# A change to a kernel

A Trainium2 kernel in raw Bass. Each change is traced through the code before it is run; then its result is given, and at the end why.

## The inputs

The reference program's inputs, by name, type and shape:

~~~text
x: float32 [625, 1024]
src: int32 [10625]
dst: int32 [10625]
edge_type_8: int32 [10625]
edge_weight: float32 [10625]
L0_gnn_W: float32 [1024, 1024]
L0_mix_Wq: float32 [1024, 1024]
L0_mix_Wk: float32 [1024, 1024]
L0_mix_Wv: float32 [1024, 1024]
L0_mix_proj: float32 [1024, 256]
L0_ffn_router_w: float32 [1024, 16]
L0_ffn_router_b: float32 [16]
L0_ffn_w_gate: float32 [16, 1024, 1408]
L0_ffn_w_up: float32 [16, 1024, 1408]
L0_ffn_w_down: float32 [16, 1408, 1024]
L0_ffn_sw_gate: float32 [1024, 1408]
L0_ffn_sw_up: float32 [1024, 1408]
L0_ffn_sw_down: float32 [1408, 1024]
L1_gnn_weight: float32 [8, 1024, 1024]
L1_gnn_root: float32 [1024, 1024]
L1_gnn_bias: float32 [1024]
L1_gnn_w_gate: float32 [2048, 1024]
L1_gnn_b_gate: float32 [1024]
L1_mix_Wqkv: float32 [1024, 3072]
L1_mix_bqkv: float32 [3072]
L1_mix_Wout: float32 [1024, 1024]
L1_mix_bout: float32 [1024]
L1_mix_omega: float32 [64, 256]
L1_ffn_w_router: float32 [1024, 8]
L1_ffn_w1: float32 [8, 1024, 64]
L1_ffn_w3: float32 [8, 1024, 64]
L1_ffn_w2: float32 [8, 64, 1024]
L1_ffn_ws1: float32 [1024, 64]
L1_ffn_ws3: float32 [1024, 64]
L1_ffn_ws2: float32 [64, 1024]
~~~

## The kernel

This version passes the check below. Parts that the changes do not touch are left out, as marked.

~~~python
import concourse.bass as bass
from concourse import mybir
ALU = mybir.AluOpType
ACT = mybir.ActivationFunctionType
F32 = mybir.dt.float32
F32R = mybir.dt.float32r
BF16 = mybir.dt.bfloat16
I32 = mybir.dt.int32
U32 = mybir.dt.uint32
U16 = mybir.dt.uint16
I16 = mybir.dt.int16
AX = mybir.AxisListType.X
N, D, T, TP = 625, 1024, 5, 125
NT, H = 628, 314
KD = D // 128
EC = 85
# ... lines 17 to 32 left out
    def __init__(self, nc, name, step=1):
        self.name, self.sem, self.step, self.n, self.at = name, nc.alloc_semaphore(name), step, 0, {}
    def up(self, *keys):
        self.n += self.step
        for k in keys:
            self.at[k] = self.n
        return self.sem, self.step
# ... lines 40 to 50 left out
    def wait_ge(self, sig, *key):
        v = sig.n if not key else sig.at.get(key[0], 0) if self.counting else sig.at[key[0]]
        if v > self.had.get(sig.name, 0):
            self.e.wait_ge(sig.sem, v)
            self.had[sig.name] = v
class Banks:
    def __init__(self, nc):
        self.ps = nc.alloc_psum_tensor("ps", [128, 8, 512], F32)
        self.emptied = [Sig(nc, f"bank{b}_emptied") for b in range(8)]
        self.begin()
    def begin(self):
        self.next, self.held, self.group, self.need, self.outs = 0, set(), {}, {}, {}
# ... lines 63 to 65 left out
        for key, got in self.group.items():
# ... lines 67 to 71 left out
    def take(self, key, n=1, wide=1):
        got, at = [], self.next
        for i in range(8):
            b = (self.next + i) % 8
            if len(got) == n:
                break
            if b in self.held or (wide == 2 and (b % 2 or b + 1 in self.held)):
                continue
            got.append(b)
            at = (b + wide) % 8
        assert len(got) == n, key
        self.next = at
        self.need[key] = [[self.last[b + j] for j in range(wide) if self.last[b + j]] for b in got]
        for i, b in enumerate(got):
            for j in range(wide):
                self.last[b + j] = (self.emptied[b], ("all", key, i))
        self.group[key] = got
        return got
    def before(self, key, i=None):
        return self.need[key][i] if i is not None else [x for y in self.need[key] for x in y]
    def out(self, key, i=0, tag=None):
        self.outs.setdefault((key, i), []).append(tag)
        return self.emptied[self.group[key][i]].sem, 1
    def done(self, key, i=0, tag=None):
        return self.emptied[self.group[key][i]], (key, i, tag)
    def empty(self, key, i=0):
        return self.emptied[self.group[key][i]], ("all", key, i)
    def one(self, b, rows=128, a=0, n=512):
        return self.ps[0:rows, b, a:a + n]
    def two(self, b, rows=slice(0, 128)):
        return self.ps[rows, b:b + 2, 0:H]
    def halves(self, b, rows=128):
        return [self.one(b, rows, 0, H), self.one(b + 1, rows, 0, H)]
def shares(k):
    return [(0, 112), (112, TP)] if k == TP else [(0, k)]
class Chunk:
    def __init__(self, key, src, n, region, keep=None, pool=False, raw=None):
        self.key, self.src, self.n, self.region, self.keep, self.pool, self.raw = key, src, n, region, keep, pool, raw
class Weights:
    def __init__(self, m):
        self.m, self.all, self.of = m, [], {}
    def add(self, key, src, n, region, **how):
        self.of[key] = len(self.all)
        self.all.append(Chunk(key, src, n, region, **how))
    def place(self, raws, rings):
        for r in range(4):
            mine = [c for c in self.all if c.region == r]
            was, held, slot, i = {}, {}, 0, 0
# ... lines 120 to 133 left out
    def due(self, key, done, ahead=None):
# ... lines 135 to 144 left out
    def at(self, name, off, n, dt=F32):
        assert off % 32 == 0 and off + n * (2 if dt in (BF16, U16, I16) else 4) <= self.size, (name, off, n)
        return self.nc.alloc_sbuf_tensor_at(name, [128, n], dt, offset=self.base + off)[:, :]
# ... lines 148 to 155 left out
def tt(e, out, x, y, op):
    return e.tensor_tensor(out, x, y, op)
# ... lines 158 to 161 left out
def lo_of(e, lo, src, hi):
    return e.tensor_tensor(lo, src, hi.bitcast(F32), ALU.subtract)
def rows(ap, k):
    return ap.rearrange("p (t d) -> p t d", t=k)
def two(ap):
    return ap.rearrange("p (i n) -> p i n", i=2)
def W2(a, lo, hi, half):
    return a[lo * 128:hi * 128, half * 512:(half + 1) * 512].rearrange("(k p) c -> p k c", p=128)
class Program:
    def __init__(self, nc, a, out):
        self.nc, self.a, self.out = nc, a, out
        self.memory(nc)
        m = self.m
# ... lines 175 to 181 stand in the diff
        self.ps = Banks(nc)
# ... lines 183 to 190 left out
        self.ident, self.iota = m["cst"][:, 0:128], m["cst"][:, 128:128 + NT]
# ... lines 192 to 194 left out
    def memory(self, nc):
# ... lines 196 to 205 left out
        def at(name, off, n, dt=F32):
            m[name] = M.at(name, off, n, dt)
        def pair(name, off, n):
            at(name + "_h", off, n, F32R)
            at(name + "_l", off + (n * 4 + 31) // 32 * 32, n, F32R)
        R1, R2, R3, U, W = self.oR1, self.oR2, self.oR3, self.oU, self.oW
# ... lines 212 to 262 left out
        places = {("B11", 0): W + 16384, ("B11", 1): W + 20480, ("T1", 0): W + 24576, ("T1", 1): W, ("T2", 0): W + 4096, ("T2", 1): W + 8192,
                  ("T4", 0): W + 12288, ("B12", 0): R3, ("B12", 1): R3 + 4096, ("B22", 0): R3 + 8192, ("B22", 1): U, ("B21", 0): U + 4096,
                  ("B21", 1): U + 8192, ("T4", 1): U + 12288}
        for (n, j), o in places.items():
            at(f"{n}_{j}", o, 1024)
            at(f"{n}_{j}_l", o, 1024, F32R)
# ... lines 269 to 274 stand in the diff
        at("csel1", U, NCB * 128, BF16)
# ... lines 276 to 279 left out
        at("inv", R1 + 40512, T * 8)
# ... lines 281 to 305 left out
        for i, n in enumerate(("zk", "zq")):
            pair(n, U + i * 10048, 2 * NT)
        pair("kp0", R3, 1280)
        pair("qp0", R3 + 10240, 1256)
        pair("va", R3 + 20320, 1280)
        pair("kw0", R3 + 30560, 256)
# ... lines 312 to 319 stand in the diff
            at(f"ol{k}", o + 2528, NT, F32R)
        at("ua", U, T * D)
        at("xnk", R3, T * D)
        at("tb", R3 + 24576, 1024)
        pair("zgp", R3 + 20480, 1024)
        pair("w1p", R3 + 32160, 1024)
# ... lines 326 to 404 left out
    def s(self, name):
        if name not in self.sigs:
            self.sigs[name] = Sig(self.nc, name)
        return self.sigs[name]
    def landed(self, name):
        name = "landed_" + RAWS.get(name, name)
        if name not in self.sigs:
            self.sigs[name] = Sig(self.nc, name, 16)
        return self.sigs[name]
    def weights(self):
        a, m = self.a, self.m
        W = self.W = Weights(m)
# ... lines 417 to 463 left out
        for h in range(2):
            for i in range(4):
                W.add(("rel", 0, h, i), W2(a["rel"][0], 2 * i, 2 * i + 2, h), 1024, 2, pool=(h, i) == (0, 0))
# ... lines 467 to 477 stand in the diff
                    W.add((n, h, i), W2(a[n], 2 * i, 2 * i + 2, h), 1024, 3)
        for h in range(2):
            for part in (1, 0):
                for i in range(4):
                    if (h, part, i) == (1, 0, 3):
                        W.add(("zgate", h, part, i), W2(a["gate"][part], 2 * i, 2 * i + 2, h), 1024, 3, keep=(m["zgp_h"], m["zgp_l"]))
# ... lines 484 to 576 left out
    def sync(self, e):
# ... lines 578 to 583 left out
        e.dma_start(m["bcol"], a["bcol"]).then_inc(*self.landed("bcol").up(0))
        e.dma_start(m["tri"], a["tri"]).then_inc(*self.landed("tri").up(0))
        for c in self.W.all:
# ... lines 587 to 589 left out
            for t in {("Wk", 2): (0, 1, 2), ("Wk", 3): (3,), ("Wk", 4): (4,)}.get(c.key, ()):
                for i, j in shares(TP):
                    e.dma_start(rows(self.x, T)[i:j, t, :], a["x"][t * TP + i:t * TP + j, :]).then_inc(*self.landed(f"x{t}").up(0))
# ... lines 593 to 599 stand in the diff
                q.wait_ge(*self.low(c.raw_over.key))
            elif c.region == 1 and c.raw in ("er0", "er1"):
                q.wait_ge(self.s("aggregated"), T - 1)
            elif c.region == 1:
                q.wait_ge(self.s("product"), self.last0)
                q.wait_ge(*self.low(self.last0))
# ... lines 606 to 612 stand in the diff
        q.wait_ge(*self.ps.done(("w2", 0), T - 1))
        for i, j in shares(TP):
# ... lines 615 to 624 left out
    def a_high(self, q, key, ahead=None):
        for c in self.W.due(key, self.split, ahead):
            q.wait_ge(self.landed(c.raw), c.key)
            self.a_place(q, c)
            q.e.activation(c.hi, c.at, ACT.Copy).then_inc(*self.s("high").up(c.key))
            self.split += 1
    def a_place(self, q, c):
        if c.over:
            q.wait_ge(self.s("product"), c.over.key)
        elif c.key in (("rw1", 0), ("zgate", 1, 0, 3)):
            q.wait_ge(self.s("x_with"), ("bg", T - 1))
# ... lines 636 to 642 stand in the diff
        elif c.region and c.slot:
            q.wait_ge(self.s("product"), self.last0 if c.region == 1 else self.last_es2)
            q.wait_ge(*self.low(self.last0 if c.region == 1 else self.last1))
    def v_low(self, q, key, ahead=None):
        for c in self.W.due(key, self.split, ahead):
            if not c.pool:
                q.wait_ge(self.s("high"), c.key)
                lo, at, hi = c.lo, c.at, c.hi
                if c.key[0] in ("rw", "rw1"):
                    lo, at, hi = (z.rearrange("p (k c) -> p k c", c=128)[:, :, i:i + 16] for z, i in ((c.hi, 16), (c.at, 16), (c.hi, 0)))
                lo_of(q.e, lo, at, hi).then_inc(*self.s("low").up(c.key))
            self.split += 1
# ... lines 655 to 666 left out
        for emptied in self.ps.before(key):
            q.wait_ge(*emptied)
        return self.ps.halves(b)
    def t_trn(self, q, key, name="T"):
        outs = self.t_pair(q, key)
        hi, lo = self.t_chunk(q, key)
        for k in range(KD):
            c = slice(k * 128, (k + 1) * 128)
            ins = mm3(q.e, outs, (hi[:, c], lo[:, c]), self.Tk(k, name), k == 0, k == KD - 1)
        ins.then_inc(*self.s("product").up(key))
    def t_by_block(self, q, name, h, nk, lhs, more=()):
        group = (name, *more, h)
        bs = self.ps.take(group, T)
# ... lines 680 to 689 left out
        group = (name, *more, h)
        if slot:
            self.ps.held, self.ps.next = set(range(8)) - set(self.slot_banks), self.slot_banks[0]
        bs = self.ps.take(group, T)
# ... lines 694 to 717 left out
        self.ps.held = set()
# ... lines 719 to 723 left out
    def v_add_x(self, q, group, h, stats=None):
# ... lines 725 to 745 left out
        self.ps.held = set(self.ps.take("Wk", 4))
# ... lines 747 to 753 left out
        self.ps.held = set()
    def t_feature(self, q, n, o):
        e, m, ps = q.e, self.m, self.ps
        bs = ps.group[n]
# ... lines 758 to 762 left out
        hi, lo = self.t_chunk(q, (n, o))
# ... lines 764 to 769 left out
        e, m, ps = q.e, self.m, self.ps
        tot = scan[0:TP, EC - 1:nb * EC:EC]
        b, = ps.take(("counts", name), 1)
        for emptied in ps.before(("counts", name)):
# ... lines 774 to 869 left out
    def v_ends(self, q, name, nb, size, scan):
        e, m, ps, S = q.e, self.m, self.ps, self.s("sorted")
        nch, end, base, n32, one, had = (m[n][0:TP, i:i + nb] for n, i in (("lg", 0), ("lg", nb), ("pr", 0), ("n32", 0), ("o1", 0), ("o2", 0)))
        group = ("counts", name)
        b = ps.group[group][0]
        before, total = ps.one(b, TP, 0, nb), ps.one(b, TP, 64, nb)
# ... lines 876 to 913 left out
    def v_placed(self, q, name, a, b, base):
        e, m, S = q.e, self.m, self.s("sorted")
        soh, ssc, st = {"weighted": ("wsoh", "wssc", "wst"), "related": ("soh", "ssc", "st1")}[name]
        of = lambda n: m[n][0:TP, a * EC:b * EC].rearrange("p (b c) -> p b c", b=b - a)
# ... lines 918 to 1004 left out
    def t_turn_norm(self, q, L, t):
        e, ps = q.e, self.ps
        buf, _ = self.layernorm_of(L)
        key = ("ln", L, t)
        bs = ps.take(key, 2)
        for emptied in ps.before(key):
# ... lines 1011 to 1054 left out
        ps = self.ps
# ... lines 1056 to 1086 left out
        key = ("ln", L, t)
# ... lines 1088 to 1128 left out
        m, ps = self.m, self.ps
# ... lines 1130 to 1141 left out
        e, m, ps = q.e, self.m, self.ps
# ... lines 1143 to 1177 left out
        bs = ps.take("kv", 4)
        for emptied in ps.before("kv"):
# ... lines 1180 to 1189 left out
        for emptied in ps.before("zs"):
# ... lines 1191 to 1200 left out
        m, ps = self.m, self.ps
        key = ("num", h, t)
        b, = ps.take(key, 1)
        for emptied in ps.before(key):
# ... lines 1205 to 1213 left out
    def a_elu_exp(self, q, piece):
        group, h, _, x0, x1, hi, _ = piece
# ... lines 1216 to 1220 left out
    def a_elu_high(self, q, piece):
        group, h, _, x0, x1, hi, _ = piece
# ... lines 1223 to 1225 left out
        e, m, ps = q.e, self.m, self.ps
# ... lines 1227 to 1264 left out
        group, h, src, x0, x1, hi, lo = piece
        key = (*group, h)
# ... lines 1267 to 1275 left out
        e, ps = q.e, self.ps
        group, h, src, x0, x1, hi, lo = piece
        key = (*group, h)
# ... lines 1279 to 1284 left out
        e, m, ps = q.e, self.m, self.ps
# ... lines 1286 to 1334 left out
        key = ("num", h, t)
# ... lines 1336 to 1340 left out
        e, m, ps = q.e, self.m, self.ps
# ... lines 1342 to 1356 left out
        e, m, ps = q.e, self.m, self.ps
# ... lines 1358 to 1375 left out
        e, m, ps, regs = q.e, self.m, self.ps, self.regs
# ... lines 1377 to 1406 left out
        e, m, ps = q.e, self.m, self.ps
# ... lines 1408 to 1427 left out
        e, m, ps = q.e, self.m, self.ps
# ... lines 1429 to 1447 left out
    def t_route(self, q, R, step):
        e, m, ps = q.e, self.m, self.ps
        if step == 0:
            key = (("rw", "rw1")[R], 0)
            outs = self.t_pair(q, key)
            both, _ = self.t_chunk(q, key)
# ... lines 1454 to 1501 left out
        e, m, ps, S = q.e, self.m, self.ps, self.s("routed")
# ... lines 1503 to 1512 left out
            ins = ts(e, lt, src, m["bcol"][:, 32:33], None, ALU.add) if R == 0 else e.tensor_copy(lt, src)
# ... lines 1514 to 1571 left out
        e, m, ps, S = q.e, self.m, self.ps, self.s("routed")
# ... lines 1573 to 1626 left out
        e, m, ps = q.e, self.m, self.ps
# ... lines 1628 to 1644 left out
        e, m, ps = q.e, self.m, self.ps
# ... lines 1646 to 1695 left out
        ps, xin = self.ps, self.m["xin"]
        bs = ps.take(("enter", x), 2)
        for emptied in ps.before(("enter", x)):
# ... lines 1699 to 1704 left out
        ps = self.ps
        bs = ps.take((n, x), 3)
        for emptied in ps.before((n, x)):
# ... lines 1708 to 1717 left out
        ps = self.ps
        bs = ps.take(("turn", x), 3)
        for emptied in ps.before(("turn", x)):
# ... lines 1721 to 1727 left out
        ps = self.ps
        bs = ps.take(("down", x), 2)
        for emptied in ps.before(("down", x)):
# ... lines 1731 to 1740 left out
        e, m, ps = q.e, self.m, self.ps
# ... lines 1742 to 1788 left out
    def a_entered(self, q, x, j):
        hi, _, src = self.entered(x, j)
# ... lines 1791 to 1797 left out
        hi, lo, src = self.entered(x, j)
# ... lines 1799 to 1804 left out
    def a_turned(self, q, x, j):
        hi, _, src = self.turned(x, j)
# ... lines 1807 to 1811 left out
        hi, lo, src = self.turned(x, j)
# ... lines 1813 to 1825 left out
        e, m, ps = q.e, self.m, self.ps
# ... lines 1827 to 1880 left out
        m, ps = self.m, self.ps
# ... lines 1882 to 1897 left out
    def p_experts(self, q):
# ... lines 1899 to 1918 left out
        for i in range(2 * T):
            if i > 6:
                q.wait_ge(self.s("combined"), i - 7)
            of = bass.IndirectOffsetOnAxis(ap=m["sgi"][0:TP, i:i + 1].bitcast(U32), axis=0)
# ... lines 1923 to 1934 left out
        m, ps = self.m, self.ps
        if slot not in self.summed_at:
# ... lines 1937 to 1939 left out
        key = ("sum", g)
# ... lines 1941 to 1964 left out
        q.e.activation(to, off, ACT.Relu, bias=m["sd"][:, 0:1], scale=-1.0).then_inc(*self.s("row_targets").up(c))
# ... lines 1966 to 1976 left out
        m, ps = self.m, self.ps
# ... lines 1978 to 1987 left out
    def p_rows(self, q):
        e, m = q.e, self.m
        for t in range(T):
            q.wait_ge(self.landed(f"y_{t}"), 7)
        q.wait_ge(self.s("feature_low"), ("q", 7, 1))
        for f, g in shares(TP):
            e.dma_start(m["row"][f:g, :], self.a["brow"][2, f:g, :]).then_inc(*self.landed("row").up("gate"))
        q.wait_ge(self.s("attention_sums"), ("out", 7, 0))
        for c in range(NW):
# ... lines 1997 to 2000 left out
            of = bass.IndirectOffsetOnAxis(ap=m["gidx"][:, c:c + 1].bitcast(U32), axis=0)
            e.indirect_dma_start(m[f"gr{c % NR}"], None, self.d_y[:, :], of).then_inc(*self.landed(f"rows{c % NR}").up(c))
# ... lines 2003 to 2006 left out
    def s_bias(self, q):
        q.wait_ge(self.s("attention_sums"), ("q", 7, 1))
        for t in range(T):
            for f, g in shares(TP):
                q.e.dma_start(self.m["ua"][f:g, t * D:(t + 1) * D], self.a["brow"][0, f:g, :]).then_inc(*self.landed("bias_of_u").up(0))
    def s_store_rows(self, q, r, blocks):
        y = rows(self.m["y"], T)
        for t in blocks:
            for h in range(2):
                q.wait_ge(*self.stored(r, h, t))
            for f, g in shares(TP):
                q.e.dma_start(self.d_y[r * N + t * TP + f:r * N + t * TP + g, :], y[f:g, t, :]).then_inc(*self.landed(f"y_{t}").up(r))
    def stored(self, r, h, t):
# ... lines 2020 to 2025 stand in the diff
            return ps.done(("Z", r), t, "c12") if h else ps.done(("X", r), t)
        return ps.done(("Z", r), t - 2, "c22") if h else ps.done(("Y", r), t - 2, "c21")
    def s_block(self, q, r, n, j):
        i = 2 * (n[1] == "2") + j
        src = W2(self.a["rel"][r], 2 * i, 2 * i + 2, int(n[2]) - 1)
        q.e.dma_start(self.m[f"{n}_{j}"].rearrange("p (k c) -> p k c", k=2), src).then_inc(*self.landed(f"{n}_{j}").up(r))
    def s_blocks(self, q):
        for j, key in ((0, ("rel", 0, 1, 2)), (1, ("rel", 0, 1, 3))):
# ... lines 2034 to 2036 left out
                    self.s_block(q, 1, n, k)
# ... lines 2038 to 2051 stand in the diff
            q.wait_ge(self.s("high"), c.key)
            lo_of(q.e, c.lo, c.at, c.hi).then_inc(*self.s("low_by_gpsimd").up(c.key))
    def t_attention(self, q):
        e, m, ps = q.e, self.m, self.ps
        q.wait_ge(*self.low(("om", 0)))
        self.t_trn(q, ("qkv", 8))
# ... lines 2058 to 2078 stand in the diff
            self.t_values(q, p, 0)
            if p < 7:
                self.t_trn(q, ("qkv", 1 + p))
# ... lines 2082 to 2087 left out
        m, ps = self.m, self.ps
# ... lines 2089 to 2094 left out
    def t_keys(self, q, p, s):
        m, ps = self.m, self.ps
        key = ("k", p, s)
        bs = ps.take(key, 3)
        for emptied in ps.before(key):
# ... lines 2100 to 2104 left out
        ins.then_inc(*self.s("attention_sums").up(key))
    def t_queries(self, q, p, s):
        m, ps = self.m, self.ps
        key = ("q", p, s)
        bs = ps.take(key, 2, 2)
        for emptied in ps.before(key):
# ... lines 2111 to 2115 left out
        ins.then_inc(*self.s("attention_sums").up(key))
    def t_values(self, q, p, s):
        m, ps = self.m, self.ps
        key = ("kv", p, s)
        b, = ps.take(key, 1)
# ... lines 2121 to 2127 stand in the diff
            R = [tuple(m[f"kp{s}_{j}"][0:TP, t * 256:(t + 1) * 256] for j in "hl")]
            ins = mm3(q.e, [ps.one(b, 128, 0, 256)], L, R, t == 0, t == T - 1)
        ins.then_inc(*self.s("attention_sums").up(key))
    def t_turn_values(self, q, p, s):
        ps = self.ps
        key = ("kw", p, s)
        b, = ps.take(key, 1)
        for emptied in ps.before(key):
            q.wait_ge(*emptied)
        q.wait_ge(*ps.done(("kv", p, s)))
        for c2 in range(2):
            ins = q.e.transpose(ps.one(b, 128, c2 * 128, 128), self.m[f"kvf{s}"][:, c2 * 128:(c2 + 1) * 128], self.ident)
        ins.then_inc(*self.s("attention_sums").up(key))
    def t_attend(self, q, p, s):
        m, ps = self.m, self.ps
        key = ("out", p, s)
# ... lines 2144 to 2150 left out
        ins.then_inc(*self.s("attention_sums").up(key))
    def pieces(self, kind, p, s):
        ps = self.ps
# ... lines 2154 to 2162 left out
        e, m, ps = q.e, self.m, self.ps
# ... lines 2164 to 2168 left out
        for i, (c, src) in enumerate(self.pieces(kind, p, s)):
# ... lines 2170 to 2173 left out
        m, ps = self.m, self.ps
# ... lines 2175 to 2180 left out
    def a_z(self, q, nm, p):
        e, m, ps = q.e, self.m, self.ps
        col = (8 if nm == "zk" else 0) + p
        bias = m["bcol"][:, col:col + 1]
# ... lines 2185 to 2187 left out
        q.wait_ge(self.s("product"), ("qkv", col))
        q.wait_ge(self.landed("bcol"), 0)
# ... lines 2190 to 2195 left out
        e.activation(zf[A, 0], ps.two(b, A), ACT.Identity, bias=bias[A]).then_inc(*ps.out(("qkv", col), 0, 0))
        e.activation(zf[B, 0], ps.two(b, A), ACT.Square, bias=bias[A]).then_inc(*ps.out(("qkv", col), 0, 1))
        e.activation(zf[B, 1], ps.two(b, B), ACT.Identity, bias=bias[B]).then_inc(*ps.out(("qkv", col), 0, 2))
        e.activation(zf[A, 1], ps.two(b, B), ACT.Square, bias=bias[B]).then_inc(*ps.out(("qkv", col), 0, 3))
    def v_z(self, q, nm, p):
        e, m, ps = q.e, self.m, self.ps
        col = (8 if nm == "zk" else 0) + p
        et = m["et0" if nm == "zk" else "et1"][:, 0:2 * NT]
        q.wait_ge(*ps.done(("qkv", col), 0, 3))
        if p:
            q.wait_ge(self.s("attention_sums"), (nm[1], p - 1, 1))
# ... lines 2207 to 2209 left out
        lo_of(e, m[nm + "_l"], et, m[nm + "_h"]).then_inc(*self.s("z_low").up((nm, p)))
    def a_attention(self, q):
        e, m, ps = q.e, self.m, self.ps
        self.a_high(q, ("qkv", 8))
        self.a_z(q, "zk", 0)
# ... lines 2215 to 2243 stand in the diff
            self.a_feature(q, "q", p, 1)
            self.a_kvf(q, p, 0)
            self.a_high(q, ("qkv", 1 + p) if p < 7 else ("root", 0, 0))
# ... lines 2247 to 2249 left out
            self.a_kvf(q, p, 1)
# ... lines 2251 to 2260 stand in the diff
        q.e.activation(self.m[f"oh{k}"], self.m["oT"][:, k * NT:(k + 1) * NT], ACT.Copy).then_inc(*self.s("out_high").up(k))
    def v_part(self, q, k):
        q.wait_ge(self.s("out_high"), k)
        lo_of(q.e, self.m[f"ol{k}"], self.m["oT"][:, k * NT:(k + 1) * NT], self.m[f"oh{k}"]).then_inc(*self.s("out_low").up(k))
    def a_kvf(self, q, p, s):
        q.wait_ge(self.s("attention_sums"), ("kv", p, s))
        if p:
            q.wait_ge(self.s("attention_sums"), ("kw", p - 1, s))
        q.e.activation(self.m[f"kvf{s}"], self.ps.one(self.ps.group["kv", p, s][0], 128, 0, 256), ACT.Copy).then_inc(*self.ps.out(("kv", p, s)))
    def a_kw(self, q, p, s):
        q.wait_ge(self.s("attention_sums"), ("kw", p, s))
        if p:
            q.wait_ge(self.s("attention_sums"), ("out", p - 1, s))
        q.e.activation(self.m[f"kw{s}_h"], self.ps.one(self.ps.group["kw", p, s][0], 128, 0, 256), ACT.Copy).then_inc(*self.ps.out(("kw", p, s), 0, "high"))
    def v_kw(self, q, p, s):
        q.wait_ge(*self.ps.done(("kw", p, s), 0, "high"))
        lo_of(q.e, self.m[f"kw{s}_l"], self.ps.one(self.ps.group["kw", p, s][0], 128, 0, 256), self.m[f"kw{s}_h"]).then_inc(*self.ps.out(("kw", p, s), 0, "low"))
    def a_out(self, q, p, s):
        num = (slice(0, 64), slice(64, 128))[s]
        q.wait_ge(self.s("attention_sums"), ("out", p, s))
        q.e.activation(two(self.m["oT"][num, p * NT:(p + 1) * NT]), self.ps.two(self.ps.group["out", p, s][0], num), ACT.Copy).then_inc(*self.ps.out(("out", p, s), 0, "num"))
    def v_out(self, q, p, s):
        num, den = ((slice(0, 64), slice(64, 128)), (slice(64, 128), slice(0, 64)))[s]
        rt = two(self.m["rt"][:, 0:NT])
        q.wait_ge(self.s("attention_sums"), ("out", p, s))
        if p:
            q.wait_ge(self.s("attended"), p - 1)
        ts(q.e, rt[num], self.ps.two(self.ps.group["out", p, s][0], den), 1e-6, None, ALU.add).then_inc(*self.ps.out(("out", p, s), 0, "den"))
    def v_tail(self, q, p):
        m, ps = self.m, self.ps
# ... lines 2291 to 2298 left out
    def v_attention(self, q):
        e, m, ps = q.e, self.m, self.ps
        self.v_low(q, ("qkv", 8))
        self.v_z(q, "zk", 0)
        self.v_low(q, ("qkv", 0))
# ... lines 2304 to 2306 left out
        for i, (j, v) in enumerate((("h", 1.0), ("l", 0.0))):
# ... lines 2308 to 2325 stand in the diff
            self.v_feature(q, "q", p, 1)
            self.v_low(q, ("qkv", 1 + p) if p < 7 else ("root", 0, 0))
# ... lines 2328 to 2333 left out
    def t_relations(self, q):
        first = lambda k, t: self.ps.done(("ln", 2, t), k // 4, "low")
        for h in range(2):
# ... lines 2337 to 2343 stand in the diff
        return lambda k: self.Tt(4 * kh + k, t)
    def mixed(self, n, i, wide=S2):
# ... lines 2346 to 2356 left out
    def block(self, r, s):
# ... lines 2358 to 2362 left out
    def t_blocks(self, q, r):
        ps = self.ps
# ... lines 2365 to 2367 left out
        for s, (n, j) in enumerate(STEPS):
            q.wait_ge(self.s("low"), ("block", r, s))
            if s == 4:
                q.wait_ge(self.s("low"), ("mixed", 2))
            if s == 2:
                q.wait_ge(self.s("low"), ("mixed", 1))
# ... lines 2374 to 2377 left out
            hi, _, lo = self.block(r, s)
            jobs = self.jobs(n)
            steps = [(x, k) for k in range(2) for x in range(len(jobs))] if j == 0 else [(x, k) for x in range(len(jobs)) for k in range(2)]
            for x, k in steps:
# ... lines 2382 to 2391 left out
                if j == 1 and k == 1:
                    ins.then_inc(*self.s("product").up(("block", r, s, x), *([("block", r, s)] if last else [])))
                elif last:
                    ins.then_inc(*self.s("product").up(("block", r, s)))
    def t_counts(self, q):
        m, ps = self.m, self.ps
        bs = ps.take("cnt", 2)
        for emptied in ps.before("cnt"):
# ... lines 2400 to 2405 left out
    def a_relations(self, q):
        for h in range(2):
            for i in range(4):
                self.a_high(q, ("rel", 0, h, i))
# ... lines 2410 to 2412 left out
                    self.a_block_high(q, 1, s)
# ... lines 2414 to 2424 stand in the diff
                if r == 1 and s in (1, 3, 4):
                    self.a_mixed(q, {1: 3, 3: 4, 4: 5}[s])
                self.a_block_leaves(q, r, s)
    def a_mixed(self, q, n):
        q.wait_ge(self.s("mixed"), n)
        q.e.activation(self.m[f"s{n}_h"], self.m[f"s{n}"], ACT.Copy).then_inc(*self.s("high").up(("mixed", n)))
    def v_mixed(self, q, n):
        q.wait_ge(self.s("high"), ("mixed", n))
        if n < 3:
            q.wait_ge(self.s("mixed"), 2 * n)
        lo_of(q.e, self.m[f"s{n}_l"], self.m[f"s{n}"], self.m[f"s{n}_h"]).then_inc(*self.s("low").up(("mixed", n)))
    def a_block_high(self, q, r, s):
        n, j = STEPS[s]
        hi, src, _ = self.block(r, s)
        if n[0] == "B":
            q.wait_ge(self.landed(f"{n}_{j}"), r)
# ... lines 2441 to 2447 left out
        q.e.activation(hi, src, ACT.Copy).then_inc(*self.s("high").up(("block", r, s)))
    def v_block_low(self, q, r, s):
        hi, src, lo = self.block(r, s)
        q.wait_ge(self.s("high"), ("block", r, s))
        lo_of(q.e, lo, src, hi).then_inc(*self.s("low").up(("block", r, s)))
    def v_block_mixed(self, q, r, n, j):
# ... lines 2454 to 2456 left out
        if r > 1:
            q.wait_ge(self.s("product"), ("block", r - 1, STEPS.index((n, j))))
        elif n in ("T1", "T2") and (n, j) != ("T1", 0):
            q.wait_ge(self.s("product"), ("rel", 0, 1, {("T1", 1): 2, ("T2", 0): 2, ("T2", 1): 3}[n, j]))
        elif (n, j) == ("T4", 0):
            q.wait_ge(self.s("product"), ("rel", 0, 1, 3))
        for z in (x, y):
            if z[0] == "B":
                q.wait_ge(self.landed(f"{z}_{j}"), r)
# ... lines 2466 to 2469 left out
        tt(q.e, m[f"{n}_{j}"], m[f"{x}_{j}"], m[f"{y}_{j}"], op).then_inc(*self.s("block_mixed").up((r, n, j)))
    def y_at(self, h, t):
        return self.m["y"][0:TP, t * D + h * 512:t * D + (h + 1) * 512]
    def a_leave(self, q, h, t):
        q.wait_ge(self.s("product"), ("rel", 0, h, "t", t))
        q.e.activation(self.y_at(h, t), self.ps.one(self.ps.group["rel", 0, h][t], TP), ACT.Copy).then_inc(*self.ps.out(("rel", 0, h), t))
    def a_block_leaves(self, q, r, s):
# ... lines 2477 to 2483 stand in the diff
            i = x if g == "Y" else h
            q.wait_ge(self.s("product"), ("block", r, s, x if g == "Y" else 2))
            q.wait_ge(self.landed(f"y_{t}"), r - 1)
# ... lines 2487 to 2492 stand in the diff
        g, tag, had, step, places = sums[s]
        for i, (h, t) in enumerate(places):
            q.wait_ge(self.s("product"), ("block", r, step, i))
# ... lines 2496 to 2501 stand in the diff
                self.v_low(q, ("rel", 0, h, i))
# ... lines 2503 to 2532 left out
        self.v_block_low(q, 1, 1)
# ... lines 2534 to 2544 stand in the diff
                self.v_block_leaves(q, r, s)
# ... lines 2546 to 2549 left out
                        self.v_block_mixed(q, r, "T3", j)
                if r == 1 and s in (1, 3, 4):
# ... lines 2552 to 2558 stand in the diff
        q.e.tensor_scalar(self.m["gtl"], self.m["gtl"], -1.0, None, ALU.mult).then_inc(*self.s("row_weights").up(1))
    def v_edges(self, q, step):
# ... lines 2561 to 2576 left out
        ps = self.ps
# ... lines 2578 to 2581 left out
        e, m, ps = q.e, self.m, self.ps
# ... lines 2583 to 2603 left out
    def p_relations(self, q):
# ... lines 2605 to 2612 left out
        for c in range(NW):
            g = 28 + 2 * c // 3
            q.wait_ge(self.s("low"), ("block", g // NSTEP + 1, g % NSTEP))
            of = bass.IndirectOffsetOnAxis(ap=m["gdst"][:, c:c + 1].bitcast(U32), axis=0)
# ... lines 2617 to 2648 left out
        for b, key, slot in self.blocks():
# ... lines 2650 to 2664 left out
        ps = self.ps
        ahead = 2
        self.ud = self.landed("bias_of_u"), 0
        for b, key, slot in self.blocks():
# ... lines 2669 to 2698 left out
        ps = self.ps
# ... lines 2700 to 2743 left out
        ps = self.ps
        key = ("turned_u", t)
# ... lines 2746 to 2759 left out
    def a_turned_u(self, q, t):
# ... lines 2761 to 2763 left out
        for j in range(2):
            hi, _, src = self.turned_u(t, j)
# ... lines 2766 to 2817 left out
    def p_gate(self, q):
        e, m = q.e, self.m
        tb = m["tb"][0:TP, :]
# ... lines 2821 to 2861 left out
    def a_ffn(self, q):
        e, m, ps = q.e, self.m, self.ps
        self.a_route(q, 1, 0)
        for j in range(NF1):
# ... lines 2866 to 2879 left out
            to, of = (slice(0, 128),) * 2 if j < NF1 - 1 else (slice(64, 128), slice(0, 64))
# ... lines 2881 to 2942 left out
def _arrays(i):
# ... lines 2944 to 2964 left out
    bqkv = f["L1_mix_bqkv"]
# ... lines 2966 to 2972 left out
    w2 = np.concatenate([f["L1_ffn_w2"].reshape(512, D), np.zeros((64, D), np.float32), f["L1_ffn_ws2"]], axis=0)
    r = {
        "x": f["x"], "cst": cst, "tri": tri, "src": f["src"], "dst": f["dst"], "edge_type_8": f["edge_type_8"],
        "edge_weight": f["edge_weight"], "bcol": bc, "om": om2,
        "proj": f["L0_mix_proj"].reshape(2, 4, 128, 256).transpose(0, 2, 1, 3).reshape(2, 128, 1024),
# ... lines 2978 to 2985 stand in the diff
    }
    return {k: np.ascontiguousarray(v) for k, v in r.items()}
# ... lines 2988 to 3001 left out
~~~

## The check

Each version is built for the chip and then run in the instruction-level simulator with its race detector on. The run must end, and the outputs must be finite and agree with the reference within bounds. A version can fail by a data race, a semaphore race, a deadlock, NaN or inf, wrong values, a read of memory that it has not written, or a refusal by the build. The simulator fills memory that was never written with NaN and refuses most reads of bytes that still belong to an earlier tile. The race detector takes semaphore waits and drains, with what follows from them, as order. Queue order serves between TensorE's matmuls and transposes, except in the row-tile case below; on another engine it does not order a compute instruction's write after an earlier compute instruction's read, whatever the distance. It also counts as data races, when nothing orders them, two engines on one PSUM bank and 32-partition quadrant, reads included; two matmuls from different row tiles of one tiling mode into one bank and quadrant; and two Pool instructions in which different Q7 cores both read or both write the same 16 partitions, the cores being counted from each operand's start partition. A wait on an engine's compute instruction covers its earlier compute instructions. Most reads of SBUF or PSUM bytes last written under another tensor's name are refused, padding included.

## Change 1, to the kernel above

~~~diff
--- before.py
+++ after.py
@@ -175,7 +175,7 @@
         self.d_xn = nc.dram_tensor("scr_xn", (TP, T * D), F32).ap()
         self.d_wedges = nc.dram_tensor("scr_wedges", (128 * NW, 4), F32).ap()
         self.d_edges = nc.dram_tensor("scr_edges", (128 * NW, 4), F32).ap()
-        self.d_y = nc.dram_tensor("scr_y", (8 * N, D), F32).ap()
+        self.d_y = nc.dram_tensor("scr_y", (9 * N, D), F32).ap()
         self.d_inv = nc.dram_tensor("scr_inv", (N, 8), F32).ap()
         self.ei = nc.dram_tensor("scr_ei", (E0 * C0 + 2 * N, D), F32).ap()
         self.eo = nc.dram_tensor("scr_eo", (E0 * C0, D), F32).ap()
@@ -269,6 +269,7 @@
         for j in range(2):
             at(f"T3_{j}", places["B12", j], 1024)
             at(f"T3_{j}_l", places["B12", j], 1024, F32R)
+        at("vrow", U + 4096, 1024)
         at("bh0", R3 + 32384, 1024, F32R)
         at("bh2", U + 16384, 1024, F32R)
         at("csel0", R3, NCB * 128, BF16)
@@ -312,8 +313,9 @@
         at("et0", R3 + 32608, 1280)
         at("rt", R3 + 37728, 640)
         at("oT", R1, 8 * NT)
-        pair("kp1", R1 + 20096, 1280)
-        pair("qp1", R1 + 30336, 1256)
+        at("vf", R1 + 17600, 640)
+        pair("kp1", R1 + 20160, 1280)
+        pair("qp1", R1 + 30400, 1256)
         for k in range(KD):
             o = (R1 + 20096 if k < 4 else R3) + (k % 4) * 5056
             at(f"oh{k}", o, NT, F32R)
@@ -467,11 +469,9 @@
         qkv = lambda c: W.add(("qkv", c), a["Wqkv"][c], 1024, 3)
         qkv(8)
         qkv(0)
-        for p in range(8):
-            qkv(16 + p)
-            if p < 7:
-                qkv(9 + p)
-                qkv(1 + p)
+        for p in range(7):
+            qkv(9 + p)
+            qkv(1 + p)
         for n in ("root", "Wout"):
             for h in range(2):
                 for i in range(4):
@@ -593,7 +593,13 @@
             if c.key == ("qkv", 8):
                 self.s_blocks(q)
             if c.key == ("qkv", 9):
-                self.s_store_rows(q, 7, (0, 1, 4, 2, 3))
+                self.s_store_rows(q, 8, (0, 1, 4, 2, 3))
+            if c.key == ("qkv", 1):
+                self.s_values(q, 0)
+            if c.key[0] == "qkv" and c.key[1] > 9:
+                self.s_values(q, c.key[1] - 9)
+            if c.key == ("root", 0, 0):
+                self.s_values(q, 7)
             if c.key == ("root", 1, 0):
                 self.s_bias(q)
             if c.raw_over:
@@ -606,7 +612,7 @@
             elif c.region == 2:
                 q.wait_ge(*self.low(self.last1))
             elif c.region == 3:
-                q.wait_ge(self.s("product"), ("block", 7, 3))
+                q.wait_ge(self.s("product"), ("block", 8, 3))
             dst = c.at.rearrange("p (k c) -> p k c", k=c.src.shape[1]) if len(c.src.shape) == 3 else c.at
             e.dma_start(dst, c.src).then_inc(*self.landed(c.raw).up(c.key))
         ov = self.out.rearrange("(t p) d -> p t d", p=TP)
@@ -636,7 +642,7 @@
         elif c.key == ("w1", 0):
             q.wait_ge(self.s("summed"), (NW - 1, 1))
         elif c.region == 3:
-            q.wait_ge(self.s("product"), ("block", 7, {"ws0": 4, "ws1": 12}[c.slot]))
+            q.wait_ge(self.s("product"), ("block", 8, {"ws0": 4, "ws1": 12}[c.slot]))
         elif c.region == 1 and c.slot != "es2":
             q.wait_ge(self.s("x_plus_xn"), T - 1)
             q.wait_ge(self.landed("placed"), 2 * T - 1)
@@ -2020,6 +2026,8 @@
         ps = self.ps
         if not r:
             return ps.done(("rel", 0, h), t)
+        if r == 8 and (h or t < 2) and t < T - 1:
+            return self.s("mixed"), ("biased", h, t)
         if t == T - 1:
             return ps.done(("V", r), h)
         if t < 2:
@@ -2038,14 +2046,27 @@
             q.wait_ge(*self.low(key))
             self.s_block(q, 1, "B11", j)
         self.s_store_rows(q, 0, range(T))
-        for r in range(1, 8):
+        for r in range(1, 9):
             if r > 1:
                 self.s_store_rows(q, r - 1, (2, 3))
-            if r < 7:
+            if r == 8:
+                q.wait_ge(self.s("product"), ("block", 8, 6))
+                for f, g in shares(TP):
+                    q.e.dma_start(self.m["vrow"][f:g, :], self.a["brow"][3, f:g, :]).then_inc(*self.landed("B21_0").up(9))
+            if r < 8:
                 for s, n, j in ((0, "B11", 0), (1, "B11", 1), (6, "B21", 0), (7, "B12", 0), (8, "B12", 1), (9, "B21", 1), (10, "B22", 0), (11, "B22", 1)):
                     q.wait_ge(self.s("product"), ("block", r, s))
                     self.s_block(q, r + 1, n, j)
                 self.s_store_rows(q, r, (0, 1, 4))
+    def s_values(self, q, p):
+        if p:
+            q.wait_ge(self.s("values_low"), p - 1)
+        else:
+            for t in range(T):
+                q.wait_ge(self.landed(f"y_{t}"), 8)
+        y = self.d_y[8 * N:9 * N, p * 128:(p + 1) * 128].rearrange("(t p) c -> p t c", p=TP)
+        for f, g in shares(TP):
+            q.e.dma_start(self.m["vf"][f:g, :].rearrange("p (t c) -> p t c", t=T), y[f:g]).then_inc(*self.landed("values").up(p))
     def p_low(self, q, key):
         c = self.W.all[self.W.of[key]]
         if c.pool:
@@ -2058,21 +2079,10 @@
         self.t_trn(q, ("qkv", 0))
         for p in range(8):
             self.t_keys(q, p, 0)
-            if not p:
-                self.t_trn(q, ("qkv", 16))
             self.t_queries(q, p, 0)
             if p:
                 self.t_attend(q, p - 1, 1)
-                self.t_trn(q, ("qkv", 16 + p))
             self.t_keys(q, p, 1)
-            bs = ps.take(("v", p), 2)
-            for emptied in ps.before(("v", p)):
-                q.wait_ge(*emptied)
-            q.wait_ge(*ps.done(("qkv", 16 + p)))
-            vf = m["oT"][:, 7 * NT:8 * NT]
-            for t in range(T):
-                ins = e.transpose(ps.one(bs[t // 4], TP, (t % 4) * 128, 128), vf[:, t * TP:(t + 1) * TP], self.ident)
-            ins.then_inc(*self.s("turned_values").up(p))
             if p < 7:
                 self.t_trn(q, ("qkv", 9 + p))
             self.t_queries(q, p, 1)
@@ -2121,7 +2131,7 @@
         for emptied in ps.before(key):
             q.wait_ge(*emptied)
         q.wait_ge(self.s("feature_low"), ("k", p, s))
-        q.wait_ge(*ps.done(("v", p), 1, "low"))
+        q.wait_ge(self.s("values_low"), p)
         q.wait_ge(self.s("halves_of_va"), 1)
         for t in range(T):
             L = tuple(m["va_" + j][0:TP, t * 256 + s * 128:t * 256 + (s + 1) * 128] for j in "hl")
@@ -2215,29 +2225,17 @@
         self.a_high(q, ("qkv", 0))
         self.a_z(q, "zq", 0)
         for t in range(T):
-            q.wait_ge(self.landed(f"y_{t}"), 7)
+            q.wait_ge(self.landed(f"y_{t}"), 8)
         for p in range(8):
+            if p:
+                self.a_values(q, p)
             self.a_feature(q, "k", p, 0)
-            if not p:
-                self.a_high(q, ("qkv", 16))
             self.a_feature(q, "q", p, 0)
             if p:
                 self.a_out(q, p - 1, 1)
-                self.a_high(q, ("qkv", 16 + p))
-            vf = m["oT"][:, 7 * NT:8 * NT]
-            q.wait_ge(self.s("product"), ("qkv", 16 + p))
-            if p:
-                q.wait_ge(self.s("turned_values"), p - 1)
-            e.activation(two(vf), ps.two(ps.group["qkv", 16 + p][0]), ACT.Identity, bias=m["bcol"][:, 40 + p:41 + p]).then_inc(*ps.out(("qkv", 16 + p)))
             self.a_feature(q, "k", p, 1)
-            for i in range(2):
-                hi, _, src = self.va(p, i)
-                q.wait_ge(self.s("turned_values"), p)
-                if p:
-                    q.wait_ge(self.s("attention_sums"), ("kv", p - 1, 1))
-                else:
-                    q.wait_ge(self.s("halves_of_va"), 1)
-                e.activation(hi, src, ACT.Copy).then_inc(*ps.out(("v", p), i, "high"))
+            if not p:
+                self.a_values(q, p)
             if p < 7:
                 self.a_high(q, ("qkv", 9 + p))
                 self.a_z(q, "zk", p + 1)
@@ -2251,10 +2249,21 @@
             self.a_out(q, p, 0)
             self.a_kw(q, p, 1)
         self.a_out(q, 7, 1)
-    def va(self, p, i):
-        ta, tb = ((0, 4), (4, 5))[i]
-        hi, lo = (self.m["va_" + j][0:TP, :].rearrange("p (t z c) -> p t z c", t=T, z=4)[:, ta:tb, 0:4:3, :] for j in "hl")
-        return hi, lo, self.ps.one(self.ps.group["v", p][i], TP, 0, (tb - ta) * 128).rearrange("p (t z c) -> p t z c", t=tb - ta, z=2)
+    def a_values(self, q, p):
+        hi, _, src = self.va(p)
+        q.wait_ge(self.landed("values"), p)
+        if p:
+            q.wait_ge(self.s("attention_sums"), ("kv", p - 1, 1))
+        else:
+            q.wait_ge(self.s("halves_of_va"), 1)
+        q.e.activation(hi, src, ACT.Copy).then_inc(*self.s("values_high").up(p))
+    def v_values(self, q, p):
+        hi, lo, src = self.va(p)
+        q.wait_ge(self.s("values_high"), p)
+        lo_of(q.e, lo, src, hi).then_inc(*self.s("values_low").up(p))
+    def va(self, p):
+        hi, lo = (self.m["va_" + j][0:TP, :].rearrange("p (t z c) -> p t z c", t=T, z=4)[:, :, 0:4:3, :] for j in "hl")
+        return hi, lo, self.m["vf"][0:TP, :].rearrange("p (t z c) -> p t z c", t=T, z=2)
     def a_part(self, q, k):
         q.wait_ge(self.s("attended"), 7)
         q.wait_ge(self.s("attention_sums"), ("out", 7, 1))
@@ -2308,18 +2317,15 @@
             vz = m["va_" + j][0:TP, :].rearrange("p (t z c) -> p t z c", t=T, z=4)
             e.memset(vz[:, :, 1:3, :].bitcast(F32), v).then_inc(*self.s("halves_of_va").up(i))
         for p in range(8):
+            if p:
+                self.v_values(q, p)
             self.v_feature(q, "k", p, 0)
-            if not p:
-                self.v_low(q, ("qkv", 16))
             self.v_feature(q, "q", p, 0)
             if p:
                 self.v_tail(q, p - 1)
-                self.v_low(q, ("qkv", 16 + p))
             self.v_feature(q, "k", p, 1)
-            for i in range(2):
-                hi, lo, src = self.va(p, i)
-                q.wait_ge(*ps.done(("v", p), i, "high"))
-                lo_of(e, lo, src, hi).then_inc(*ps.out(("v", p), i, "low"))
+            if not p:
+                self.v_values(q, p)
             if p < 7:
                 self.v_low(q, ("qkv", 9 + p))
                 self.v_z(q, "zk", p + 1)
@@ -2337,7 +2343,7 @@
             self.t_nat(q, "rel", h, KD, self.Tt, None if h else first, more=(0,))
             if not h:
                 self.t_counts(q)
-        for r in range(1, 8):
+        for r in range(1, 9):
             self.t_blocks(q, r)
         self.ps.next = 6
     def part(self, kh, t):
@@ -2414,11 +2420,11 @@
             for t in range(T):
                 self.a_leave(q, h, t)
         self.a_mixed(q, 2)
-        for r in range(1, 8):
+        for r in range(1, 9):
             for s in range(NSTEP):
                 if s + 2 < NSTEP:
                     self.a_block_high(q, r, s + 2)
-                elif r < 7:
+                elif r < 8:
                     self.a_block_high(q, r + 1, s + 2 - NSTEP)
                 elif s == NSTEP - 2:
                     self.a_high(q, ("qkv", 8), 1)
@@ -2477,7 +2483,7 @@
         ps = self.ps
         copies = {1: ("Y", "p1", [(0, 0), (0, 1)]), 5: ("Y", "u2", [(1, 0), (1, 1)]), 8: ("Y", "u3", [(1, 2), (1, 3)]),
                   9: ("V", None, [(0, 4)]), 11: ("V", None, [(1, 4)]), 13: ("Y", "c21", [(0, 2), (0, 3)])}
-        if s not in copies:
+        if s not in copies or (r == 8 and copies[s][1] in (None, "c21")):
             return
         g, tag, places = copies[s]
         for x, (h, t) in enumerate(places):
@@ -2487,6 +2493,11 @@
             q.e.activation(self.y_at(h, t), ps.one(ps.group[g, r][i], TP), ACT.Copy).then_inc(*ps.out((g, r), i, tag))
     def v_block_leaves(self, q, r, s):
         ps = self.ps
+        for g, n, tag, step, at, (h, t) in ((("V", 0, None, 9, 2, (0, 4)), ("V", 1, None, 11, 2, (1, 4)), ("Y", 0, "c21", 13, 0, (0, 2)), ("Y", 1, "c21", 13, 1, (0, 3))) if r == 8 else ()):
+            if step == s:
+                q.wait_ge(self.s("product"), ("block", r, s, at))
+                q.wait_ge(self.landed(f"y_{t}"), r - 1)
+                self.v_bias(q, h, self.y_at(h, t), ps.one(ps.group[g, r][n], TP)).then_inc(*ps.out((g, r), n, tag))
         sums = {8: ("Z", "c22", "u3", 3, [(1, 2), (1, 3)]), 9: ("X", None, "p1", 9, [(0, 0), (0, 1)]), 11: ("Z", "c12", "u2", 11, [(1, 0), (1, 1)])}
         if s not in sums:
             return
@@ -2496,6 +2507,12 @@
             q.wait_ge(*ps.done(("Y", r), i, had))
             y = self.y_at(h, t)
             tt(q.e, y, ps.one(ps.group[g, r][i], TP), y, ALU.add).then_inc(*ps.out((g, r), i, tag))
+            if r == 8:
+                q.wait_ge(*ps.done((g, r), i, tag))
+                self.v_bias(q, h, y, y).then_inc(*self.s("mixed").up(("biased", h, t)))
+    def v_bias(self, q, h, y, of):
+        q.wait_ge(self.landed("B21_0"), 9)
+        return tt(q.e, y, of, self.m["vrow"][0:TP, h * 512:(h + 1) * 512], ALU.add)
     def v_relations(self, q):
         for h in range(2):
             for i in range(4):
@@ -2534,11 +2551,11 @@
         self.v_mixed(q, 2)
         for j in range(2):
             self.v_block_mixed(q, 1, "T2", j)
-        for r in range(1, 8):
+        for r in range(1, 9):
             for s in range(NSTEP):
                 if s + 2 < NSTEP:
                     self.v_block_low(q, r, s + 2)
-                elif r < 7:
+                elif r < 8:
                     self.v_block_low(q, r + 1, s + 2 - NSTEP)
                 elif s == NSTEP - 2:
                     self.v_low(q, ("qkv", 8), 1)
@@ -2552,7 +2569,7 @@
                     self.v_mixed(q, {1: 3, 3: 4, 4: 5}[s])
                 if r == 1 and s > 4 and s % 2:
                     self.v_counts(q, (s - 5) // 2)
-                if s > 9 and r < 7:
+                if s > 9 and r < 8:
                     self.v_block_mixed(q, r + 1, *(("T1", 0), ("T1", 1), ("T2", 0), ("T2", 1))[s - 10])
         self.v_weights(q)
         q.e.memset(self.m["sd"][:, 0:1], 1.0).then_inc(*self.s("row_weights").up())
@@ -2978,8 +2995,8 @@
         "Wk": cb(f["L0_mix_Wk"]), "Wq": cb(f["L0_mix_Wq"]), "WvT": f["L0_mix_Wv"].T, "W0": f["L0_gnn_W"],
         "rw": twice(f["L0_ffn_router_w"]), "swg": cb(f["L0_ffn_sw_gate"]), "swu": cb(f["L0_ffn_sw_up"]),
         "swd": f["L0_ffn_sw_down"], "wg": f["L0_ffn_w_gate"], "wu": f["L0_ffn_w_up"], "wd": f["L0_ffn_w_down"],
-        "rel": f["L1_gnn_weight"], "root": f["L1_gnn_root"], "gate": f["L1_gnn_w_gate"].reshape(2, D, D),
-        "brow": np.broadcast_to(np.stack([f["L1_gnn_bias"], f["L1_mix_bout"], f["L1_gnn_b_gate"]])[:, None, :], (3, TP, D)),
+        "rel": np.concatenate([f["L1_gnn_weight"], f["L1_mix_Wqkv"][None, :, 2 * D:]], axis=0), "root": f["L1_gnn_root"], "gate": f["L1_gnn_w_gate"].reshape(2, D, D),
+        "brow": np.broadcast_to(np.stack([f["L1_gnn_bias"], f["L1_mix_bout"], f["L1_gnn_b_gate"], bqkv[2 * D:]])[:, None, :], (4, TP, D)),
         "Wqkv": cb(f["L1_mix_Wqkv"]), "Wout": f["L1_mix_Wout"],
         "rw1": twice(f["L1_ffn_w_router"]), "w1": cb(w1), "w3": cb(w3), "w13": cb(w13)[0], "w2": w2,
         "sel": sel,
~~~

### Trace

1. The hunks, in order.
- `scr_y` grows from 8N to 9N rows.
- `vrow` is new at U+4096, on the bytes of `B21_0`.
- `vf` is new at R1+17600 (640 fp32). `kp1` and `qp1` move up 64 bytes.
- Weight chunks `qkv` 16..23 go.
- `sync` stores y round 8, issues `s_values(0..7)`, and gates region 3 on block 8. `a_place` likewise.
- `stored` uses `mixed` keys `("biased", h, t)` for six places of round 8.
- `s_blocks` runs r = 1..8, and loads `vrow` under the `B21_0` semaphore, key 9.
- `s_values` copies DRAM to `vf`, semaphore `values`.
- PE loses `qkv 16+p` and the transposes `("v", p)`. `t_values` waits `values_low`.
- ACT and DVE get `a_values`/`v_values`; `va` reads `vf`.
- Relations run to r = 8. In round 8 V and c21 move from ACT to DVE with a bias, and X and Z get a second add.
- Host arrays: `rel` has 9 entries and `brow` 4.

2. Layout. `oT` is 8·628·4 = 20096 bytes, so its block 7 covers R1+17584..20096. `vf` covers R1+17600..20160. `kp1` is 2·5120 bytes, 20160..30400; `qp1` is 2·5024, 30400..40448. `inv` starts at 40512. All offsets divide by 32. Whether a live small tile lies in 40384..40448 is in left-out lines; no printed name does.

3. Does `oT` block 7 hit a live `vf`? `a_out(7, 0)` waits for `attention_sums ("out",7,0)`. PE got there through `t_values(7, 0)`, which has `q.wait_ge(self.s("values_low"), p)`. `v_values` waits for `values_high`, so both readers are finished. `oh0` at R1+20096 also touches the last 64 bytes, but `a_part` waits for `attended` 7 and `("out",7,1)`. Each later read uses the name that wrote the bytes. The question closes there.

4. `vf` refills. p=0: all `y_t` at 8 are awaited, then two DMAs add 32 to `values`. ACT waits for 32, DVE waits for ACT, and `values_low` 0 releases p=1, whose total is 64. At p=7, issued before `("root",0,0)`, `values_low` 6 is awaited and the total is 256. No two rounds are in flight together, so no partial count can meet a wait. Keys 10..15 give p = 1..6 and root gives 7: every p occurs once.

5. DRAM. `y` rows 8N..9N are all stored by `s_store_rows(q, 8, (0,1,4,2,3))` and awaited. The Trainium skill's DMA page says one DMA reading another's data needs the completion semaphore; it is waited on in full. The Pool gathers view all of `d_y`, but follow `("out",7,0)`, which is downstream of `values` and so of the round-8 stores.

6. Can the `y_t` round-8 increments meet a wait for 7? Every writer of y in round 8 first waits for `y_t` at r-1: ACT copies by their line, DVE V and c21 by the new line, and X/Z through `done(("Y", r), i, had)`. Stores of round 8 therefore follow a full 7.

7. Store conditions. The `biased` keys made are s=8: (1,2),(1,3); s=9: (0,0),(0,1); s=11: (1,0),(1,1). `stored` asks for exactly `(h or t < 2) and t < T - 1`: (0,0),(0,1),(1,0..3). The rest, (0,2),(0,3) and t=4, use Y c21 and V. The in-place second add waits for `done((g, r), i, tag)` of the first, so the read-after-write on DVE is held.

8. Moving c21 to DVE mixes ACT and DVE on a Y bank's counter. Would the tag be numbered wrongly? Numbering code is left out, but `("kw", p, s)` already needs ACT "high" before DVE "low", and `v_kw` waits for "high". The same ACT-then-DVE order leaves c21 last. Its real increment follows PE's step 13, after u3 was drained.

9. `vrow`. The DMA waits for `("block", 8, 6)`, the very condition under which `B21_0` is reloaded in other rounds. The first reader is `v_bias` at s=8, which waits for `B21_0` key 9. Deadlock? Sync needs only PE step 6 and the y stores of round 7; DVE makes low 10 before its s=8 leave, and PE step 6 needs nothing from that leave. Partitions 0..124 are written and 0..124 read.

10. Who overwrites `vrow`? `zk_h` is at U..U+5024 and `zk_l` follows. The last `vrow` read is the c21 add at s=13, on DVE, after the lows at s=12, so the low→PE→ACT chain to `zk` does not by itself cover it. `v_z` has the wait on PE's `("k", p-1, 1)`, which marks DVE as a writer of the pair. DVE queue order alone is not enough under the check. Between stand `v_weights` and `v_z`'s three left-out lines. The in-place `gtl` multiply right after `v_weights` carries no wait of its own, which suggests own-semaphore waits in there, and such a wait would cover the earlier c21 add. The deciding lines are not printed; no printed line shows the race.

11. `va`. ACT writes `va_h` at the start of p, after `("kv", p-1, 1)`. Its own `a_kvf(p-1, 1)` already waited for that, so moving it forward cannot lock. p=0 waits for `halves_of_va` 1. `va_l` is written after `values_high`. The view is [125, 5, 2, 64] on both sides, which matches `vf`'s 5·128 columns.

12. Queue order. W now runs 8, 0, 9, 1, 10, 2, ..., and PE, ACT and DVE each consume 9+p then 1+p. Eight chunks removed leaves an even shift. `s_values(p)` before `qkv 9+p` needs `values_low` p-1, made at the top of iteration p-1 (or inside p=0), before anything wanting `qkv 9+p`. s_values(1) waits for values of p=0, which need `qkv` 8, 0 and 9 only. No cycle.

13. Banks. PE takes fewer groups per p; `before` still waits for the previous holder. Up to the `z` of `qkv 9+p`, ACT and DVE empty in PE's order: features, `out(p-1,1)` (DVE only here), keys, `z`. The removed `done(("v",p),1,"low")` is replaced by `values_low`.

14. Values. `rel[8]` is `Wqkv[:, 2D:]` and `brow[3]` is `bqkv[2D:]`; column block p·128 of y is the former chunk 16+p plus its bias, in natural rows, as the transposes gave. Rounds 1..7 already use this block scheme with hi/lo splits, so accuracy should be like theirs. DVE adds take one PSUM and one SBUF input, both at partition 0: legal.

15. Weighing. No fault is shown. The riskiest access is `zk` over `vrow`, resting on unseen waits in `v_weights`; next is `vf` under `oT`, closed by `values_low` before `("kv",7,0)`. The forecast is a pass, with a data race as the main alternative.

Verdict before the run: it passes the check (chance of passing: 75 in 100).

### Result

The version passed the check. It also gave the right result on a Trainium2 chip.

## Why change 1 passed

A near version deadlocked:

~~~text
DeadlockException: Deadlock detected!
simulate(): machine quiescent with 35 timeline(s) still parked — deadlock:
  core 0 I-11040: parked on SemWait { wait: SyncWait { sync_type: semaphore, id: 106, ant_name: Some("bank6_emptied"), wait_mode: sem_ge_imm, wait_value: Some(102), wait_reg: None }, receive_overhead_ns: 29 }
  core 0 I-18162: parked on SemWait { wait: SyncWait { sync_type: semaphore, id: 135, ant_name: Some("attention_sums"), wait_mode: sem_ge_imm, wait_value: Some(3), wa
~~~

From that version to this one:

~~~diff
--- before.py
+++ after.py
@@ -2080,11 +2080,9 @@
         for p in range(8):
             self.t_keys(q, p, 0)
-            if not p:
-                self.t_trn(q, ("qkv", 9))
             self.t_queries(q, p, 0)
             if p:
                 self.t_attend(q, p - 1, 1)
             self.t_keys(q, p, 1)
-            if 0 < p < 7:
+            if p < 7:
                 self.t_trn(q, ("qkv", 9 + p))
             self.t_queries(q, p, 1)
@@ -2233,6 +2231,4 @@
                 self.a_values(q, p)
             self.a_feature(q, "k", p, 0)
-            if not p:
-                self.a_high(q, ("qkv", 9))
             self.a_feature(q, "q", p, 0)
             if p:
@@ -2325,6 +2321,4 @@
                 self.v_values(q, p)
             self.v_feature(q, "k", p, 0)
-            if not p:
-                self.v_low(q, ("qkv", 9))
             self.v_feature(q, "q", p, 0)
             if p:
~~~

The change could most easily have broken where attention's PSUM banks are reused. Relations end with `self.ps.next = 6`. The take in `t_pair` is not printed, but its printed end returns `self.ps.halves(b)`, which is banks b and b+1. With one even pair per call, `("qkv", 8)` gets banks 6, 7 and `("qkv", 0)` gets 0, 1. `("k", 0, 0)` then gets 2, 3, 4.

The near version took `("qkv", 9)` next. Bank 5 is odd, so it got 6, 7. `("q", 0, 0)` then got 0 to 3, and `("k", 0, 1)` got 4, 5, 6. Bank 6 is emptied by `a_z(q, "zk", 1)`, which stands on ACT after `a_feature(q, "k", 0, 1)`, and that needs the sums of `("k", 0, 1)`. The message fits: one instruction is parked on `bank6_emptied` and another on `attention_sums` at 3, the count of `("k", 0, 1)` after k and q.

In the passing version `self.t_trn(q, ("qkv", 9 + p))` comes after `self.t_keys(q, p, 1)`. Now `("q", 0, 0)` gets 6, 7, 0, 1, `("k", 0, 1)` gets 2, 3, 4 and `("qkv", 9)` gets 6, 7. Each is emptied in the order in which it was filled. The rule comes from the code: a take must not need a bank whose emptying stands, on its engine, behind a wait on that same take.

The trace in hindsight. The forecast was right. Step 13 decided it: "ACT and DVE empty in PE's order" is the property that the near version lost. Step 12 matched the order of the weight chunks. Neither formed the bank numbers, though `self.ps.next = 6` and `take` nearly give them, so the closest deadlock was closed by a general statement. One sentence of step 14 is false: "DVE adds take one PSUM and one SBUF input" does not hold for the second add of X and Z in round 8, `self.v_bias(q, h, y, y)`, which reads `y` and `vrow`, both in SBUF. Both start at partition 0, so the step's conclusion that the adds are legal stands. 

Step 10 left an overwrite race open, step 8 relied on unprinted numbering, and step 2 could not name every tile in the last 64 bytes. The pass shows that none of these fails in the check. The chip run gave the right result, but it does not by itself prove that the accesses are ordered.

To carry over. When takes are removed or moved in a rotating PSUM allocator, recompute the bank numbers for the first trips and check that each reused bank is emptied on its engine before that engine waits on the group that reuses it.
